# A change to a kernel

A Trainium2 kernel in raw Bass. Each change is traced through the code before it is run; then its result is given, and at the end why.

## The inputs

The reference program's inputs, by name, type and shape:

~~~text
x: float32 [2048, 256]
adj: float32 [2048, 2048]
L0_gnn_Wq: float32 [256, 2048]
L0_gnn_Wk: float32 [256, 2048]
L0_gnn_Wv: float32 [256, 2048]
L0_gnn_Wout: float32 [2048, 256]
L1_gnn_W1: float32 [256, 64]
L1_gnn_W2: float32 [64, 64]
L1_gnn_W3: float32 [256, 64]
L1_gnn_U1: float32 [2, 256, 256]
L1_gnn_U2: float32 [2, 256, 256]
L1_gnn_U3: float32 [2, 256, 256]
L1_gnn_gamma: float32 [256]
L1_gnn_beta: float32 [256]
L2_gnn_W: float32 [256, 256]
L2_gnn_b: float32 [256]
L3_gnn_weight: float32 [256, 256]
~~~

## The kernel

This version passes the check below. Parts that the changes do not touch are left out, as marked.

~~~python
from contextlib import ExitStack
import concourse.bass as bass
from concourse import mybir
F32 = mybir.dt.float32
F16 = mybir.dt.float16
BF16 = mybir.dt.bfloat16
I32 = mybir.dt.int32
U32 = mybir.dt.uint32
ALU = mybir.AluOpType
ACT = mybir.ActivationFunctionType
X = mybir.AxisListType.X
ABSMAX = bass.bass_isa.ReduceOp.absmax
ds = bass.ds
P = 128
N, D, HEADS = 2048, 256, 8
T = N // P
KC = D // P
CH = N // (N // HEADS)
ROWS = N // HEADS
BANK = 512
MASKED = -1.0e6
FAR = -2.0 ** 100
H_SCALE = 16.0
P_SCALE = 32768.0
VW_SCALE = 2.0 ** -7
LN_EPS = 1e-5
LO_GAIN = 2048.0
# ... lines 28 to 33 stand in the diff
CLIP = ((0.01, 0.01, 0.2), (0.1,) * 6)
L2_ROOM = 128.0
BELOW_LOW = 0.02
AIM = ((3.0, 4.0, 2.0, 0.0), (3.0,) * 7)
TOP_BITS = float(0x3F802000)
class Chain:
    def __init__(self, engine, sem, base=0):
        self.engine, self.sem, self.base, self.n = engine, sem, base, 0
    def __call__(self, ins):
        self.note(ins)
        self.wait()
    def wait(self):
        self.engine.wait_ge(self.sem, self.base + self.n)
    def note(self, ins):
        self.n += 1
        ins.then_inc(self.sem, 1)
def nodes(ap):
    return ap.rearrange("(q p c) d -> p c q d", q=2, p=P, c=CH)
def permuted(ap):
    return ap.rearrange("p (r c) -> p c r", c=CH)
def in_order(ap):
    return ap.rearrange("d (q p c) -> d c q p", q=2, p=P, c=CH)
def normalize_stats(nc, eng, chain, x, stats, mv):
    for t in range(T):
        chain.note(nc.vector.bn_stats(stats[:, t, :], x[:, t, :]))
    chain.wait()
    for t in range(T):
        chain.note(nc.vector.bn_aggr(mv[:, t, :], stats[:, t, :]))
    chain.wait()
def build(nc, a, out):
    g = ExitStack()
    def sb(stack, name, shape, dt=F32):
        return stack.enter_context(nc.sbuf_tensor(name, shape, dt))
    def ps(stack, name, shape, dt=F32):
        return stack.enter_context(nc.psum_tensor(name, shape, dt))
    with g:
        def phase(run, *args, **kwargs):
            own = []
            def sem(name):
                own.append(nc.alloc_semaphore(name))
                return own[-1]
            run(nc, sb, ps, sem, *args, **kwargs)
            nc.clear_and_free_semaphores(own)
            nc.all_engine_barrier()
        bias_d = nc.dram_tensor("bias_scratch", (T, P, N), F32, kind="Internal").ap()
        at_d = nc.dram_tensor("adjT_scratch", (T, P, 2 * N), F16, kind="Internal").ap()
        x_d = nc.dram_tensor("x_scratch", (P, T, D), F32, kind="Internal").ap()
        acc = sb(g, "acc", [P, T, D])
        ident = sb(g, "ident", [P, P])
        am = sb(g, "am", [P, 4])
        winv = sb(g, "winv", [P, 4])
        sc = sb(g, "sc", [P, 8])
        halfp = sb(g, "halfp", [P, T])
        deg = sb(g, "deg", [P, 2, T])
        row_mask = sb(g, "row_mask", [P, 2, 2 * T])
        scales = sb(g, "scales", [P, 4, T])
        wtop = sb(g, "weight_tops", [P, 8])
        ident16 = sb(g, "ident16", [P, P], BF16)
        gb = sb(g, "gamma_beta", [P, 2, D])
        with ExitStack() as c:
            WH = [sb(c, f"w{n}_hi", [P, KC, N], F16) for n in "qkv"]
# ... lines 95 to 102 stand in the diff
        with ExitStack() as c:
            Y = sb(c, "y", [P, T, D])
            XA = acc
            with ExitStack() as c1:
                w1, w3 = sb(c1, "w1", [P, KC, 64]), sb(c1, "w3", [P, KC, 2, 64])
                w2 = sb(c1, "w2", [64, 2, 64])
                Xp = [sb(c1, f"x_{n}", [P, T, D], F16) for n in ("hi", "lo")]
                Xf = [sb(c1, f"xf_{n}", [P, T, D], F16) for n in ("hi", "lo")]
                Xb = [sb(c1, f"xb_{n}", [P, T, D], F16) for n in ("hi", "lo")]
                QT, KT = sb(c1, "logit_q", [P, N]), sb(c1, "logit_k", [P, N])
                for step in range(2):
                    X_ = (Y, XA)[step]
                    phase(refresh, f"qk{step}", acc if step == 0 else XA, X_, ident, halfp, norm=(step == 0),
                          logits=(w1, w2, w3, QT, KT), raw=[a["L1_gnn_" + w] for w in ("W1", "W2", "W3")], parts=Xp, rows=X_SCALE, first=3 * step)
                    phase(nucleus, f"nuc{step}", QT, KT, Xp, XA, ident,
                          ([a["L1_gnn_U1"][step], a["L1_gnn_U2"][step]] + [a["L1_gnn_U3"][0], a["L1_gnn_U3"][1]] * step, at_d, scales, ident16, Y, sc,
                           Xp, Xf, Xb, step), (w1, w2, w3))
            AT = sb(c, "adjT", [P, T, 2, T, P], F16)
            W3, bb = sb(c, "l3_w", [P, KC, D]), sb(c, "l2_bias", [P, D])
            l2_out, l3_in, l3_out = sb(c, "l2_out", [P, 2, T]), sb(c, "l3_in", [P, T]), sb(c, "l3_out", [P, T])
            Hq = [sb(c, f"h_{n}", [P, T, D], F16) for n in ("hi", "lo")]
# ... lines 124 to 130 stand in the diff
    extremes, largest, powers, w_hi, stats_done = sem("extremes"), sem("largest"), sem("powers"), sem("w_hi"), sem("stats_done")
    rstd_done, aimed, rectified, h_tp, h_hi, h_lo = (sem(s) for s in ("rstd_done", "aimed", "rectified", "h_tp", "h_hi", "h_lo"))
    ident_made = sem("ident_made")
    with ExitStack() as c:
        stage = [sb(c, f"w_stage{n}", [P, KC, N]) for n in range(3)]
        hx = sb(c, "hx", [P, T, D])
        stats, mv = sb(c, "stats", [P, T, 6]), sb(c, "mv", [P, T, 2])
        rstd, minus = sb(c, "rstd", [P, T]), sb(c, "minus_mean", [P, T])
        ext = sb(c, "ext", [P, 8])
        wo = acc
        tp = [ps(c, f"h_tp{n}", [P, BANK]) for n in range(8)]
        block = nc.Block()
        with block:
            @block.sync
            def _(sp):
                sp.dma_start(hx[:, :, :], a["x"].rearrange("(t p) d -> p t d", p=P)).then_inc(x_loaded, 16)
# ... lines 147 to 152 stand in the diff
                                 nodes(a["x"])[:, :, q, :]).then_inc(rest_loaded, 16)
                sp.wait_ge(rest_loaded, 32)
            @block.gpsimd
            def _(pl):
                nc.gpsimd.memset(ident[:, :], 0.0).then_inc(pool, 1)
                pl.wait_ge(pool, 1)
                nc.gpsimd.affine_select(out=ident[:, :], in_=ident[:, :], compare_op=ALU.not_equal, fill=1.0, base=0,
                                        pattern=[[-1, P]], channel_multiplier=1).then_inc(ident_made, 1)
                nc.gpsimd.memset(halfp[:, :], -0.5).then_inc(pool, 1)
                pl.wait_ge(stats_done, 1)
                nc.gpsimd.tensor_scalar(rstd[:, :], mv[:, :, 1], LN_EPS, None, ALU.add).then_inc(pool, 1)
                pl.wait_ge(pool, 3)
                nc.gpsimd.tensor_tensor(rstd[:, :], rstd[:, :], halfp[:, :], ALU.pow).then_inc(rstd_done, 1)
                pl.wait_ge(extremes, 1)
                nc.gpsimd.partition_all_reduce(am[:, :], ext[:, 0:4], P, ABSMAX).then_inc(largest, 1)
            @block.vector
            def _(v):
                link = Chain(v, dve)
                v.wait_ge(x_loaded, 16)
                normalize_stats(nc, v, link, hx, stats, mv)
                nc.vector.memset(ext[:, :], 0.0).then_inc(stats_done, 1)
                def extreme(n):
                    v.wait_ge(w_loaded[n], 16)
                    w = stage[n][:, :, :] if n < 3 else wo[:, :, :]
                    link.note(nc.vector.tensor_reduce(ext[:, 4 + n:5 + n], w, mybir.AxisListType.XY, ALU.max, apply_absolute_value=True))
                def remainder(b):
                    k, t0 = b % KC, b // KC * BANK
                    v.wait_ge(h_hi, b + 1)
                    nc.vector.tensor_tensor(hT_lo[:, k, t0:t0 + BANK], tp[b][:, :], hT_hi[:, k, t0:t0 + BANK],
                                            ALU.subtract).then_inc(h_lo, 1)
                v.wait_ge(rstd_done, 1)
                v.wait_ge(stats_done, 1)
# ... lines 185 to 189 left out
                link.wait()
# ... lines 191 to 195 left out
                nc.vector.reciprocal(winv[:, :], am[:, :]).then_inc(powers, 1)
                link(nc.vector.tensor_scalar(sc[:, 0:1], am[:, 0:1], am[:, 1:2], 2.0 ** -12, ALU.mult, ALU.mult))
                link(nc.vector.tensor_scalar(sc[:, 1:2], sc[:, 0:1], -1.0, None, ALU.mult))
                link(nc.vector.tensor_scalar(sc[:, 4:5], am[:, 2:3], am[:, 3:4], 2.0 ** -12, ALU.mult, ALU.mult))
                link(nc.vector.reciprocal(sc[:, 5:6], sc[:, 0:1]))
                link(nc.vector.tensor_scalar(sc[:, 2:3], sc[:, 5:6], 2.0, None, ALU.mult))
                link(nc.vector.tensor_scalar(sc[:, 3:4], sc[:, 5:6], MASKED, None, ALU.mult))
# ... lines 203 to 205 left out
                for n in range(3):
                    v.wait_ge(w_hi, n + 1)
                    link(nc.vector.scalar_tensor_tensor(out=WL[n][:, :, :], in0=stage[n][:, :, :], scalar=winv[:, n:n + 1],
                                                        in1=WH[n][:, :, :], op0=ALU.mult, op1=ALU.subtract))
            @block.scalar
            def _(s):
                s.wait_ge(aimed, 1)
                for t in range(T):
                    nc.scalar.activation(hx[:, t, :], hx[:, t, :], ACT.Relu, bias=minus[:, t:t + 1], scale=rstd[:, t:t + 1]).then_inc(rectified, 1)
                for b in range(2 * T // 4):
                    k, t0 = b % KC, b // KC * BANK
                    s.wait_ge(h_tp, b + 1)
                    nc.scalar.activation(hT_hi[:, k, t0:t0 + BANK], tp[b][:, :], ACT.Copy).then_inc(h_hi, 1)
                s.wait_ge(powers, 1)
                for n in range(3):
                    nc.scalar.activation(WH[n][:, :, :], stage[n][:, :, :], ACT.Copy, scale=winv[:, n:n + 1]).then_inc(w_hi, 1)
            @block.tensor
            def _(pe):
                pe.wait_ge(ident_made, 1)
                for b in range(2 * T // 4):
                    k, t0 = b % KC, b // KC * 4
                    pe.wait_ge(rectified, t0 + 4)
# ... lines 228 to 244 stand in the diff
        B = [sb(c, f"adj_bias{q}", [P, N]) for q in range(2)]
        AT = [sb(c, f"adjT{q}", [P, 2, T, P], F16) for q in range(2)]
        col = sb(c, "col_parts", [P, T, T])
        TP = [ps(c, f"adj_tp{q}", [P, N]) for q in range(2)]
        FREE = 2
        block = nc.Block()
        with block:
            @block.sync
            def _(sp):
                def store(i, u):
                    n, q, turn = AHEAD * i + u, u % 2, 2 * i + u // 2
                    sp.wait_ge(made, n + 1 + FREE)
                    sp.dma_start(bias_d[ds(n, 1), :, :].rearrange("a p m -> p (a m)"), B[q][:, :]).then_inc(stored[q], 16)
# ... lines 258 to 265 stand in the diff
                for q in range(2):
                    sp.wait_ge(stored[q], 16 * CH + 16)
                    sp.wait_ge(at_stored[q], 16 * CH + 16)
            @block.tensor
            def _(pe):
                with pe.Fori(0, T // AHEAD) as i:
                    for u in range(AHEAD):
                        n, q = AHEAD * i + u, u % 2
                        pe.wait_ge(loaded[u], 16 * i + 16)
                        rows_u = permuted(A[u][:, :])
                        for h in range(2):
                            pe.wait_ge(lo_done, 2 * n + h + 1)
                            for t in range(T // 2 * h, T // 2 * (h + 1)):
                                last = nc.tensor.transpose(TP[q][:, t * P:(t + 1) * P], rows_u[:, t // 2, t % 2 * P:(t % 2 + 1) * P], ident[:, :])
# ... lines 280 to 283 left out
            def _(s):
                def tile(i, u):
                    n, q, turn = AHEAD * i + u, u % 2, 2 * i + u // 2
                    s.wait_ge(loaded[u], 16 * i + 16)
                    s.wait_ge(made, n + 1)
                    nc.scalar.activation(W[q][:, :].rearrange("p (c r) -> p c r", c=CH), permuted(A[u][:, :]), ACT.Copy,
                                         accum_out=deg[:, 0, ds(n, 1)]).then_inc(copied, 1)
                    s.wait_ge(at_stored[q], 16 * turn + 16)
                    for h in range(2):
                        s.wait_ge(tposed, 2 * n + h + 1)
                        nc.scalar.activation(half(AT[q][:, 0, :, :], h), TP[q][:, HALF * h:HALF * (h + 1)], ACT.Copy,
                                             scale=A_SCALE).then_inc(hi_done, 1)
                with s.Fori(0, T // AHEAD - 1) as i:
                    for u in range(AHEAD):
                        tile(i, u)
                        s.wait_ge(copied, AHEAD * i + u + 1)
                        s.dma_start(A[u][:, :], rows[ds(2 * i + 2 + u // 2, 1), u % 2, :, :].rearrange("a p m -> p (a m)")).then_inc(loaded[u], 16)
# ... lines 301 to 303 left out
            def _(v):
# ... lines 305 to 313 left out
                with v.Fori(0, T // AHEAD) as i:
                    for u in range(AHEAD):
# ... lines 316 to 323 left out
                        for h in range(2):
# ... lines 325 to 327 left out
                            nc.vector.scalar_tensor_tensor(out=half(AT[q][:, 1, :, :], h), in0=TP[q][:, HALF * h:HALF * (h + 1)],
                                                           scalar=A_SCALE, in1=half(AT[q][:, 0, :, :], h),
                                                           op0=ALU.mult, op1=ALU.subtract).then_inc(lo_done, 1)
                link = Chain(v, dve)
                v.wait_ge(lo_done, 2 * T + 2 * FREE)
                nc.vector.tensor_reduce(deg[:, 1, :], col[:, :, :], X, ALU.add).then_inc(summed, 1)
# ... lines 334 to 340 left out
def attend(nc, sb, ps, sem, wout, bias_d, acc, ident, winv, sc, WH, WL, hT_hi, hT_lo, row_mask, later):
    (wo_loaded, wo_hi_s, wo_lo_s, proj, proj_hi, bank_free, vw_free, scores, logits_read, bias_loaded, maxed, exped,
     hi_s, lo_s, hi_turned, lo_turned, av_done, av_free, chain, ready) = (sem("att_" + s) for s in (
        "wo_loaded", "wo_hi", "wo_lo", "proj", "proj_hi", "bank_free", "vw_free", "scores", "logits_read", "bias_loaded", "maxed",
        "exped", "hi", "lo", "hi_turned", "lo_turned", "av_done", "av_free", "chain", "ready"))
    a, deg, scales, ident16, halfp, gb, x_d, wtop = later
    raw_here, params_here, vec, bases, powed, ratios, largest, spread, shifted_s = (sem("later_" + s) for s in (
        "raw_weights", "params", "vec", "bases", "powed", "ratios", "largest", "spread", "shifted"))
    SHIFT_RING = 2
    x_stored = [sem(f"x_stored{n}") for n in range(SHIFT_RING)]
    bias_par = [bias_loaded, sem("att_bias_loaded1")]
# ... lines 352 to 354 left out
    with ExitStack() as c:
        VT = [sb(c, f"vT_{n}", [P, KC, N], F16) for n in ("hi", "lo")]
        QT = [sb(c, f"qT_{n}", [P, KC, N], F16) for n in ("hi", "lo")]
        KT = [sb(c, f"kT_{n}", [P, KC, N], F16) for n in ("hi", "lo")]
# ... lines 359 to 366 left out
        minus, spare = sb(c, "minus", [P, 1]), sb(c, "att_spare", [P, 2])
# ... lines 368 to 385 left out
        with block:
            @block.sync
            def _(sp):
                def bias(t, par):
                    sp.dma_start(B[par][:, :], bias_d[ds(t, 1), :, :].rearrange("a p m -> p (a m)")).then_inc(bias_par[par], 16)
                def turned(i, par):
                    sp.wait_ge(hi_s, i + 1)
                    sp.wait_ge(av_done, i - 1 + PT_FREE)
                    sp.sem_inc(ready, 1)
                    sp.dma_start_transpose(PT[par][0][:, :, :], EH[:, :]).then_inc(hi_turned, 16)
                    sp.wait_ge(lo_s, i + 1 + LO_FREE)
                    sp.sem_inc(ready, 1)
# ... lines 398 to 531 left out
            def _(pl):
                pl.wait_ge(bases, 1)
# ... lines 534 to 536 left out
                pl.wait_ge(ratios, 1)
                nc.gpsimd.partition_all_reduce(top[:, 4:7], top[:, 0:3], P, ABSMAX).then_inc(largest, 1)
            @block.scalar
            def _(s):
                def exp(i, par):
# ... lines 542 to 548 left out
                    nc.scalar.activation(EH[:, :], E[par][:, :], ACT.Copy, scale=P_SCALE).then_inc(hi_s, 1)
                def evacuate(h, n):
                    with s.Fori(0, 2) as u:
                        for b in range(4):
                            s.wait_ge(proj, PER_HEAD * h + 8 * n + 4 * u + b + 1)
                            source, to = batch(n, u, b)
                            nc.scalar.activation(to[0], source, ACT.Copy, scale=VW_SCALE if n == 3 else 1.0).then_inc(proj_hi, 1)
                def begin(h):
                    s.wait_ge(wo_loaded, 16 * (h + 1))
                    nc.scalar.activation(WO[0][:, :, :], wo_st[:, :, :], ACT.Copy, scale=winv[:, 3:4]).then_inc(wo_hi_s, 1)
# ... lines 559 to 573 left out
            def _(v):
                nc.vector.memset(minus[:, :], MASKED).then_inc(bank_free, BANKS_FREE)
# ... lines 576 to 728 left out
def onward(nc, sb, ps, sem, a, src, add, shifted_d, at_d, AT, at_here, ident, halfp, gb, scales, wtop, W3, bb, l2_out, l3_in, l3_out, Hq):
    w_loaded, turned_w, copied_w, rows_done, one = (sem("onw_" + s) for s in ("w_loaded", "turned_w", "copied_w", "rows", "one"))
# ... lines 731 to 733 left out
    QUAD = 4
    QUADS = T // QUAD
    ASKS = ((0, 0), (0, 1), (1, 0), (0, 2), (1, 1), (0, 3), (1, 2), (1, 3))
    with ExitStack() as c:
# ... lines 738 to 740 left out
        stats, mv = sb(c, "onw_stats", [P, 2, T, 6]), sb(c, "onw_mv", [P, 2, T, 2])
        rstd, minus = sb(c, "onw_rstd", [P, 2, T]), sb(c, "onw_minus", [P, T])
# ... lines 743 to 751 left out
        with block:
            @block.sync
            def _(sp):
# ... lines 755 to 762 left out
                for t in range(T):
                    sp.dma_start(AT[:, t, :, :, :].rearrange("p x m n -> p (x m n)"), at_d[t, :, :]).then_inc(at_here[t], 16)
            @block.gpsimd
            def _(pl):
                def power(n):
                    x, b = ASKS[n]
                    q = slice(QUAD * b, QUAD * (b + 1))
                    pl.wait_ge(asked, n + 1)
                    nc.gpsimd.tensor_tensor(rstd[:, x, q], rstd[:, x, q], halfp[:, q], ALU.pow).then_inc(powed, 1)
# ... lines 772 to 774 left out
            def _(pe):
# ... lines 776 to 793 left out
                pe.wait_ge(w_loaded, 48)
# ... lines 795 to 806 left out
            def _(s):
                def normal(b):
                    s.wait_ge(aimed, b + 1)
                    for t in range(QUAD * b, QUAD * (b + 1)):
                        nc.scalar.activation(H[:, t, :], add[:, t, :], ACT.Relu, bias=minus[:, t:t + 1], scale=rstd[:, 1, t:t + 1]).then_inc(made, 1)
# ... lines 812 to 817 left out
                def cut(b):
                    if b == 0:
                        s.wait_ge(rows_done, 1)
                    for t in range(QUAD * b, QUAD * (b + 1)):
                        if t % 2 == 0:
                            s.wait_ge(prod_s, t // 2 + 1)
                        nc.scalar.activation(Hq[0][:, t, :], product_of(t), ACT.Copy, scale=l2_in[:, 0, t:t + 1]).then_inc(cut_s, 1)
                        if b:
                            s.wait_ge(lo_s, t - QUAD + 1)
                        nc.scalar.activation(rest[:, t % QUAD, :], product_of(t), ACT.Copy, scale=l2_in[:, 1, t:t + 1]).then_inc(cut_s, 1)
# ... lines 828 to 835 left out
            def _(v):
                link = Chain(v, dve)
                def stats_of(x, b):
                    of = (src, add)[x]
                    tiles = range(QUAD * b, QUAD * (b + 1))
                    for t in tiles:
                        link.note(nc.vector.bn_stats(stats[:, x, t, :], of[:, t, :]))
                    link.wait()
                    for t in tiles:
                        link.note(nc.vector.bn_aggr(mv[:, x, t, :], stats[:, x, t, :]))
                    link.wait()
                    nc.vector.tensor_scalar(rstd[:, x, QUAD * b:QUAD * (b + 1)], mv[:, x, QUAD * b:QUAD * (b + 1), 1], LN_EPS, None,
                                            ALU.add).then_inc(asked, 1)
                def centre(b):
                    for t in range(QUAD * b, QUAD * (b + 1)):
                        link.note(nc.vector.scalar_tensor_tensor(out=src[:, t, :], in0=src[:, t, :], scalar=mv[:, 0, t, 0:1], in1=gb[:, 0, :],
                                                                 op0=ALU.subtract, op1=ALU.mult))
                def onto(b):
                    v.wait_ge(powed, ASKS.index((0, b)) + 1)
                    v.wait_ge(x_here[b], 16)
                    link.wait()
# ... lines 857 to 859 left out
                    link.wait()
# ... lines 861 to 908 left out
def last(nc, sb, ps, sem, AT, at_here, ident, ident16, halfp, W3, bb, acc, spent, Hq, l2_out, l3_in, l3_out, out):
    biased, prod_s, added, asked, powed, aimed, made, tp_s, xt_s, u_s, hi_s, lo_s, sum_s, xs_s, final, stored, dve = (
        sem("last_" + s) for s in ("biased", "product", "added", "asked", "powed", "aimed", "made", "turned", "xT", "weighted", "hi", "lo",
                                   "sum", "xs", "final", "stored", "dve"))
    QUAD = 4
    QUADS = T // QUAD
    EARLY = T - QUAD
    with ExitStack() as c:
# ... lines 917 to 921 left out
        stats, mv = sb(c, "l3_stats", [P, T, 6]), sb(c, "l3_mv", [P, T, 2])
        rstd, minus = sb(c, "l3_rstd", [P, T]), sb(c, "l3_minus", [P, T])
# ... lines 924 to 929 left out
        with block:
            @block.sync
            def _(sp):
                for t in range(T):
                    sp.wait_ge(final, t + 1)
                    sp.dma_start(nodes(out)[:, t // 2, t % 2, :], acc[:, t, :]).then_inc(stored, 16)
                sp.wait_ge(stored, 16 * T)
            @block.gpsimd
            def _(pl):
                def bias(tiles):
                    for t in tiles:
                        nc.gpsimd.tensor_tensor(acc[:, t, :], acc[:, t, :], bb[:, :], ALU.add).then_inc(biased, 1)
                for b in range(QUADS):
# ... lines 943 to 947 left out
                    pl.wait_ge(asked, b + 1)
                    nc.gpsimd.tensor_tensor(rstd[:, q], rstd[:, q], halfp[:, q], ALU.pow).then_inc(powed, 1)
            @block.tensor
            def _(pe):
                def second(t):
                    pe.wait_ge(at_here[t], 16)
# ... lines 954 to 978 left out
                def third(t, tiles):
# ... lines 980 to 984 left out
                    pe.wait_ge(lo_s, tiles[-1] + 1)
# ... lines 986 to 1010 left out
            def _(s):
                for b in range(QUADS):
# ... lines 1013 to 1015 left out
                    for t in range(QUAD * b, QUAD * (b + 1)):
                        nc.scalar.activation(H[b % 2][:, t % QUAD, :], acc[:, t, :], ACT.Relu, bias=minus[:, t:t + 1], scale=rstd[:, t:t + 1]).then_inc(made, 1)
# ... lines 1018 to 1023 left out
                    for t in range(QUAD * b, QUAD * (b + 1)):
                        nc.scalar.activation(Gq[0][:, t, :], product_of(t), ACT.Copy, scale=l3_in[:, t:t + 1]).then_inc(hi_s, 1)
                for t in range(T):
# ... lines 1027 to 1029 left out
                    nc.scalar.activation(xs[:, t % QUAD, :], PR[t % 4][:, 0:D], ACT.Relu, scale=l3_out[:, t:t + 1]).then_inc(xs_s, 1)
            @block.vector
            def _(v):
# ... lines 1033 to 1043 left out
                def aim(b):
                    q = slice(QUAD * b, QUAD * (b + 1))
                    link.wait()
                    nc.vector.tensor_scalar(rstd[:, q], mv[:, q, 1], LN_EPS, None, ALU.add).then_inc(asked, 1)
                    v.wait_ge(powed, b + 1)
                    nc.vector.scalar_tensor_tensor(out=minus[:, q], in0=mv[:, q, 0], scalar=-1.0, in1=rstd[:, q],
                                                   op0=ALU.mult, op1=ALU.mult).then_inc(aimed, 1)
                def remainder(b):
                    for t in range(QUAD * b, QUAD * (b + 1)):
                        v.wait_ge(hi_s, t // 2 * 2 + 2)
                        nc.vector.scalar_tensor_tensor(out=Gq[1][:, t, :], in0=product_of(t), scalar=l3_in[:, t:t + 1], in1=Gq[0][:, t, :],
                                                       op0=ALU.mult, op1=ALU.subtract).then_inc(lo_s, 1)
# ... lines 1056 to 1061 left out
                remainder(QUADS - 1)
                for t in range(T):
                    v.wait_ge(xs_s, t + 1)
                    nc.vector.tensor_tensor(acc[:, t, :], acc[:, t, :], xs[:, t % QUAD, :], ALU.add).then_inc(final, 1)
def refresh(nc, sb, ps, sem, name, src, dst, ident, halfp, norm=False, weight=None, onto=None, logits=None,
            raw=None, parts=None, rows=None, bias=None, lo_gain=None, first=0):
    (stats_done, rstd_done, dve, centred, ready, tp_s, xt_s, prod_s, u_read, q_s, q_read, w_loaded, scaled, biased, w2_s, w2_read, halved) = (
        sem(f"{name}_{s}") for s in ("stats_done", "rstd_done", "dve", "centred", "ready", "turned", "xT", "product", "u_read",
                                     "qk", "qk_read", "w_loaded", "scaled", "biased", "w2", "w2_read", "halved"))
    QUAD = 4
    QUADS = T // QUAD
    turn = weight is not None or logits is not None
# ... lines 1074 to 1079 stand in the diff
            xT = [sb(c, f"{name}_xT{n}", [P, KC, BANK]) for n in range(2)]
            TP = [[ps(c, f"{name}_tp{n}{k}", [P, BANK]) for k in range(KC)] for n in range(2)]
        if weight is not None:
            W = sb(c, name + "_w", [P, KC, D])
            U = [ps(c, f"{name}_u{n}", [P, BANK]) for n in range(2)]
        if logits is not None:
            w1, w2, w3, QT, KT = logits
            Q, K = ps(c, name + "_q", [64, BANK]), ps(c, name + "_k", [P, BANK])
            w2x, w3x = w2[:, :, :].rearrange("p a n -> p (a n)"), w3[:, :, :, :].rearrange("p k a n -> p k (a n)")
        block = nc.Block()
        with block:
            if norm:
                @block.sync
                def _(sp):
                    sp.dma_start(w1[:, :, :], raw[0].rearrange("(k p) n -> p k n", p=P)).then_inc(w_loaded, 16)
                    for n in range(2):
                        sp.dma_start(w3[:, :, n, :], raw[2].rearrange("(k p) n -> p k n", p=P)).then_inc(w_loaded, 16)
                        sp.dma_start(w2[:, n, :], raw[1]).then_inc(w_loaded, 16)
            if weight is not None:
                @block.sync
                def _(sp):
                    sp.dma_start(W[:, :, :], weight.rearrange("(k p) d -> p k d", p=P)).then_inc(w_loaded, 16)
# ... lines 1102 to 1109 stand in the diff
                        nc.gpsimd.tensor_tensor(bias[0][:, t, :], bias[0][:, t, :], bias[1][:, :], ALU.add).then_inc(biased, 1)
            if turn:
                @block.tensor
                def _(pe):
                    def turned(b):
                        if norm:
                            pe.wait_ge(ready, QUAD * b + QUAD)
                        if b >= first + 2:
                            pe.wait_ge(xt_s, KC * (b - first - 1))
                        for k in range(KC):
                            for m in range(QUAD):
                                last = nc.tensor.transpose(TP[b % 2][k][:, m * P:(m + 1) * P], dst[:, QUAD * b + m, k * P:(k + 1) * P], ident[:, :])
# ... lines 1122 to 1139 left out
                    if weight is not None:
                        pe.wait_ge(w_loaded, 16)
                    if norm:
                        pe.wait_ge(halved, 1)
                    for b in range(first, QUADS):
# ... lines 1145 to 1147 left out
                    products(QUADS - 1)
                    if logits is not None:
                        pe.wait_ge(q_read, 2 * (QUADS - first))
                        for b in range(first, QUADS):
                            nc.tensor.matmul(TP[b // 2][b % 2][:, :], w2x, QT[0:64, b * BANK:(b + 1) * BANK],
                                             start=True, stop=True).then_inc(w2_s, 1)
            @block.scalar
            def _(s):
                def turned_copies(b):
                    s.wait_ge(tp_s, b - first + 1)
                    if b >= first + 2:
                        s.wait_ge(prod_s, b - first - 1)
                    for k in range(KC):
                        nc.scalar.activation(xT[b % 2][:, k, :], TP[b % 2][k][:, :], ACT.Copy).then_inc(xt_s, 1)
                if first:
# ... lines 1163 to 1171 stand in the diff
                        for t in range(QUAD * (b - 2), QUAD * (b - 1)):
                            if weight is not None:
                                s.wait_ge(u_read, t + 1)
                            elif norm:
                                s.wait_ge(ready, t + 1)
                            nc.scalar.activation(rest[:, t, :], dst[:, t, :], ACT.Copy,
                                                 scale=rows if isinstance(rows, float) else rows[:, t:t + 1]).then_inc(scaled, 1)
            @block.vector
            def _(v):
                link = Chain(v, dve)
                def read(b):
                    v.wait_ge(prod_s, b - first + 1)
                    if weight is not None:
                        for m in range(QUAD):
                            t, u = QUAD * b + m, U[m // 2][:, m % 2 * D:(m % 2 + 1) * D]
                            if onto is None:
                                nc.vector.tensor_copy(dst[:, t, :], u).then_inc(u_read, 1)
# ... lines 1189 to 1194 left out
                def cut(b):
                    tiles = range(QUAD * b, QUAD * b + QUAD)
                    v.wait_ge(scaled, QUAD * b + QUAD)
                    for t in tiles:
                        link.note(nc.vector.tensor_copy(parts[0][:, t, :], rest[:, t, :]))
                    link.wait()
                    for t in tiles:
                        to = parts[1] if lo_gain is None else rest
                        link.note(nc.vector.tensor_tensor(to[:, t, :], rest[:, t, :], parts[0][:, t, :], ALU.subtract))
                    if lo_gain is not None:
                        link.wait()
# ... lines 1206 to 1220 stand in the diff
                    if parts and b:
                        cut(b - 1)
                if parts:
                    cut(QUADS - 1)
                if logits is not None:
                    for b in range(first, QUADS):
                        v.wait_ge(w2_s, b - first + 1)
                        nc.vector.tensor_copy(QT[:, b * BANK:(b + 1) * BANK], TP[b // 2][b % 2][:, :]).then_inc(w2_read, 1)
def nucleus(nc, sb, ps, sem, name, QT, KT, parts, out, ident, diffusion, next_logits):
    weights, at_d, scales, ident16, y, sc, Xp, Xf, Xb, step = diffusion
    jobs = [(Xp, 2)] if step == 0 else [(Xf, 1), (Xb, 1)]
    (u_loaded, hi_loaded, lo_loaded, s_prod, rsc_s, xs_s, parts_s, rest_cut, s_tp, s_xt, weighted, y_s) = (
        sem(f"{name}_{s}") for s in ("u_loaded", "at_hi", "at_lo", "s_product", "row_scales", "xs", "xs_hi", "xs_lo", "xs_turned",
                                     "xs_T", "weighted", "y"))
    (scores, peaked, exped, masked_s, rs_s, tp_s, hi_s, rest_s, lo_s, prod_s, out_s, minus_made) = (
        sem(f"{name}_{s}") for s in ("scores", "peaked", "exped", "masked", "kept_inverse", "turned", "hi", "rest", "lo", "product",
                                     "out", "minus_made"))
    (asked, flagged, pchain) = (sem(f"{name}_{s}") for s in ("asked", "flagged", "pool_chain"))
    (aimed, summed, hi_used) = (sem(f"{name}_{s}") for s in ("aimed", "summed", "at_hi_used"))
    (c_tp, c_xt, c_prod, c_read, c_done) = (sem(f"{name}_{s}") for s in ("after_tp", "after_xT", "after_product", "after_read", "after"))
    w1, w2, w3 = next_logits
    w2x, w3x = w2[:, :, :].rearrange("p a n -> p (a n)"), w3[:, :, :, :].rearrange("p k a n -> p k (a n)")
# ... lines 1243 to 1245 left out
    with ExitStack() as c:
# ... lines 1247 to 1252 left out
        minus16 = sb(c, name + "_minus", [P, P], BF16)
# ... lines 1254 to 1284 left out
        SP = L[1][:, 3 * BANK:4 * BANK]
# ... lines 1286 to 1289 left out
        DIFFUSED = ((10, 13, T), (5, 9, 13))[step]
# ... lines 1291 to 1294 left out
        with block:
            @block.sync
            def _(sp):
                for n, u in enumerate(weights):
                    sp.dma_start(U[:, n, :, :], u.rearrange("(k p) d -> p k d", p=P)).then_inc(u_loaded, 16)
                for t in range(T):
                    if t:
                        sp.wait_ge(hi_used, t)
                    sp.dma_start(AH[:, :, :].rearrange("p m n -> p (m n)"), at_d[t, :, 0:N]).then_inc(hi_loaded, 16)
                    if t:
                        sp.wait_ge(s_prod, len(jobs) * t)
                    sp.dma_start(AL[:, :, :].rearrange("p m n -> p (m n)"), at_d[t, :, N:2 * N]).then_inc(lo_loaded, 16)
            @block.tensor
            def _(pe):
                def product_hi(t, n):
                    rows = jobs[n][0]
# ... lines 1311 to 1321 left out
                def product_lo(t, n):
                    rows = jobs[n][0]
# ... lines 1324 to 1349 left out
                def weigh(t):
# ... lines 1351 to 1357 left out
                    nc.tensor.matmul(WEIGHTED, ident[:, :], y[:, t, :], start=False, stop=True).then_inc(weighted, 1)
# ... lines 1359 to 1378 left out
                def multiply(g, k):
# ... lines 1380 to 1409 left out
                    if k == 0:
                        pe.wait_ge(y_s, DIFFUSED[g])
# ... lines 1412 to 1425 left out
                def after(n):
                    tiles = (2 * n, 2 * n + 1) if step == 0 else (n,)
                    pe.wait_ge(out_s, tiles[-1] + 1)
# ... lines 1429 to 1436 left out
                    if step:
                        for k in range(KC):
                            nc.tensor.matmul(TP[1][:, 0:D], cT[:, k * P:(k + 1) * P], U[:, 3, k, :], start=(k == 0), stop=False)
                        nc.tensor.matmul(TP[1][:, 0:D], ident[:, :], y[:, n, :], start=False, stop=True).then_inc(c_prod, 1)
# ... lines 1441 to 1514 left out
            def _(s):
                def rows_of(t):
# ... lines 1517 to 1521 left out
                    for n in range(2):
                        o = (n if step else 0) * D
                        nc.scalar.activation(xs[:, t % RING, n, :], SUMS[t % 2][:, o:o + D], ACT.Copy, scale=rsc[:, n, t:t + 1]).then_inc(xs_s, 1)
                    if step == 0:
                        s.wait_ge(xs_s, 2 * t + 2)
                        for n, part in enumerate((Xf, Xb)):
                            nc.scalar.activation(part[0][:, t, :], xs[:, t % RING, n, :], ACT.Copy,
                                                 scale=X_SCALE if n == 0 else sc[:, 6:7]).then_inc(parts_s, 1)
# ... lines 1530 to 1537 left out
                def results(tiles, follows):
                    for t in tiles:
                        if follows:
                            turned_rows(t - 1)
                        rows_of(t)
                        if follows:
                            weighted_rows(t - 1)
                        follows = True
# ... lines 1546 to 1553 left out
                def sums(g, n):
# ... lines 1555 to 1557 left out
                    for k in range(G):
                        tile = e[:, g % 2, k, 0:N]
                        for x, (rule, to) in enumerate(((ACT.Relu, excess), (ACT.Sign, signs))):
# ... lines 1561 to 1563 left out
                            nc.scalar.activation(aside[x], tile, rule, bias=minus_t[:, k:k + 1], scale=1.0, accum_out=to[:, k:k + 1]).then_inc(summed, 1)
                    s.wait_ge(summed, before + 2 * G)
                def halves(g, k):
                    i = G * g + k
                    for q in range(4):
                        to = [PT[x][:, 4 * q:4 * q + 4, :].rearrange("p a b -> p (a b)") for x in range(2)]
                        s.wait_ge(tp_s, 4 * i + q + 1)
                        nc.scalar.activation(to[0], TP[0], ACT.Copy, scale=P_SCALE).then_inc(hi_s, 1)
                        s.wait_ge(rest_s, 4 * i + q + 1)
                        nc.scalar.activation(to[1], TP[1], ACT.Copy, scale=P_SCALE).then_inc(lo_s, 1)
                def product(g, k):
# ... lines 1575 to 1577 left out
                    nc.scalar.activation(out[:, i, :], PR[k % 2], ACT.Copy, scale=rs[:, i:i + 1]).then_inc(out_s, 1)
# ... lines 1579 to 1592 left out
                def last_halves(k):
                    i = LAST + k
                    for q in range(4):
                        s.wait_ge(tp_s, 4 * i + q + 1)
                        nc.scalar.activation(PT[0][:, 4 * q:4 * q + 4, :].rearrange("p a b -> p (a b)"), L[0][:, q * BANK:(q + 1) * BANK], ACT.Copy,
                                             scale=P_SCALE).then_inc(hi_s, 1)
                for k in range(G):
                    exp(0, k)
                BESIDE = (range(0, 1), range(1, 2), range(2, 3), range(3, G if step else DIFFUSED[0]))
                for k in range(G):
                    exp(1, k)
                    results(BESIDE[k], k > 0)
                if step:
                    sums(1, 0)
                    results(range(G, G + 1), True)
                    sums(1, 1)
                last_result(DIFFUSED[0] - 1)
                if step:
                    sums(1, 2)
                for k in range(G):
                    halves(0, k)
                    exp(2, k)
# ... lines 1615 to 1622 stand in the diff
                last_result(DIFFUSED[1] - 1)
                for n in AFTER[0]:
                    after(n)
                for k in range(G):
                    halves(1, k)
                    exp(3, k)
# ... lines 1629 to 1636 stand in the diff
                last_result(DIFFUSED[2] - 1)
                for n in AFTER[1]:
                    after(n)
                for k in range(G):
                    halves(2, k)
                    product(2, k)
                if DIFFUSED[2] < T:
                    results(range(DIFFUSED[2], T), False)
                    last_result(T - 1)
# ... lines 1646 to 1657 left out
            def _(pl):
                link = Chain(pl, pchain)
                def spread(n):
                    pl.wait_ge(asked, n)
# ... lines 1662 to 1666 left out
            def _(v):
# ... lines 1668 to 1682 left out
                def begin(g, tiles):
# ... lines 1684 to 1687 left out
                    v.wait_ge(exped, G * g + tiles[-1] + 1)
# ... lines 1689 to 1742 left out
                def rest_parts(*tiles):
                    for t in tiles:
                        v.wait_ge(parts_s, 2 * t + 2)
                        for r, part in enumerate((Xf, Xb)):
                            nc.vector.scalar_tensor_tensor(out=part[1][:, t, :], in0=xs[:, t % RING, r, :], scalar=X_SCALE if r == 0 else sc[:, 6:7],
                                                           in1=part[0][:, t, :], op0=ALU.mult, op1=ALU.subtract).then_inc(rest_cut, 1)
# ... lines 1749 to 1771 left out
                def look_tiles(g, ks, behind={}):
# ... lines 1773 to 1778 left out
                    tiles = range(ks.start, ks.stop)
# ... lines 1780 to 1798 left out
                def ask_any(rows, n=0):
                    if rows.free_size() > 1:
                        nc.vector.tensor_reduce(ask[:, n:n + 1], rows, X, ALU.max).then_inc(asked, 1)
                    else:
                        nc.vector.tensor_copy(ask[:, n:n + 1], rows).then_inc(asked, 1)
                def answered(n):
                    v.wait_ge(flagged, n)
                def copies(ks):
                    tiles = range(ks.start, ks.stop)
# ... lines 1808 to 1902 left out
                def last_rests(k):
                    i = LAST + k
                    for q in range(4):
                        v.wait_ge(hi_s, 4 * i + q + 1)
                        nc.vector.scalar_tensor_tensor(out=PT[1][:, 4 * q:4 * q + 4, :].rearrange("p a b -> p (a b)"),
                                                       in0=L[0][:, q * BANK:(q + 1) * BANK], scalar=P_SCALE,
                                                       in1=PT[0][:, 4 * q:4 * q + 4, :].rearrange("p a b -> p (a b)"),
                                                       op0=ALU.mult, op1=ALU.subtract).then_inc(lo_s, 1)
# ... lines 1911 to 1913 left out
                nc.vector.tensor_scalar(minus16[:, :], ident[:, :], -1.0 / P_SCALE, None, ALU.mult).then_inc(minus_made, 1)
# ... lines 1915 to 2063 left out
def kernel(**inputs):
# ... lines 2065 to 2070 left out
    for name in _INS:
        a = _np.ascontiguousarray(inputs[name])
        arrays[f"in_{name}_dram"] = a
        args[name] = nc.dram_tensor(f"in_{name}_dram", a.shape, _mybir.dt.from_np(a.dtype), kind="ExternalInput").ap()
# ... lines 2075 to 2078 left out
~~~

## The check

Each version is built for the chip and then run in the instruction-level simulator with its race detector on. The run must end, and the outputs must be finite and agree with the reference within bounds. A version can fail by a data race, a semaphore race, a deadlock, NaN or inf, wrong values, a read of memory that it has not written, or a refusal by the build. The simulator fills memory that was never written with NaN and refuses most reads of bytes that still belong to an earlier tile.

## Change 1, to the kernel above

~~~diff
--- before.py
+++ after.py
@@ -28,6 +28,7 @@
 A_SCALE = 64.0
 X_SCALE = 1024.0
 P_NUC = 0.9
+ADJ_AHEAD = 4
 G = 4
 CUTS = (4, 7)
 FIRST_AT = (0.475, 0.3)
@@ -95,8 +96,12 @@
             WL = [sb(c, f"w{n}_lo", [P, KC, N], F16) for n in "qkv"]
             hT_hi = sb(c, "hT_hi", [P, KC, N], F16)
             hT_lo = sb(c, "hT_lo", [P, KC, N], F16)
-            phase(setup, a, bias_d, acc, ident, am, winv, sc, halfp, WH, WL, hT_hi, hT_lo)
-            phase(adjacency, a["adj"], bias_d, at_d, sc, ident, deg, row_mask)
+            with ExitStack() as c1:
+                rows_here = [nc.alloc_semaphore(f"adj_rows_here{u}") for u in range(ADJ_AHEAD)]
+                rows = [sb(c1, f"adj_rows{u}", [P, N]) for u in range(ADJ_AHEAD)]
+                phase(setup, a, bias_d, acc, ident, am, winv, sc, halfp, WH, WL, hT_hi, hT_lo, rows, rows_here)
+                phase(adjacency, a["adj"], bias_d, at_d, sc, ident, deg, row_mask, rows, rows_here)
+                nc.clear_and_free_semaphores(rows_here)
             phase(attend, a["L0_gnn_Wout"], bias_d, acc, ident, winv, sc, WH, WL, hT_hi, hT_lo, row_mask,
                   (a, deg, scales, ident16, halfp, gb, x_d, wtop))
         at_here = [nc.alloc_semaphore(f"adjT_here{t}") for t in range(T)]
@@ -124,7 +129,9 @@
             phase(onward, a, Y, acc, x_d, at_d, AT, at_here, ident, halfp, gb, scales, wtop, W3, bb, l2_out, l3_in, l3_out, Hq)
             phase(last, AT, at_here, ident, ident16, halfp, W3, bb, acc, Y, Hq, l2_out, l3_in, l3_out, out)
         nc.clear_and_free_semaphores(at_here)
-def setup(nc, sb, ps, sem, a, bias_d, acc, ident, am, winv, sc, halfp, WH, WL, hT_hi, hT_lo):
+def adjacency_rows(adj):
+    return adj.rearrange("(q p c) m -> c q p m", q=2, p=P, c=CH)
+def setup(nc, sb, ps, sem, a, bias_d, acc, ident, am, winv, sc, halfp, WH, WL, hT_hi, hT_lo, adj_rows, adj_here):
     w_loaded = [sem(f"{w}_loaded") for w in ("wq", "wk", "wv", "wout")]
     x_loaded, rest_loaded = sem("x_loaded"), sem("rest_loaded")
     dve, pool = sem("setup_dve"), sem("setup_pool")
@@ -147,6 +154,8 @@
                 for n, w in enumerate(("Wq", "Wk", "Wv")):
                     sp.dma_start(stage[n][:, :, :], a["L0_gnn_" + w].rearrange("(k p) n -> p k n", p=P)).then_inc(w_loaded[n], 16)
                 sp.dma_start(wo[:, :, :], a["L0_gnn_Wout"].rearrange("(t p) d -> p t d", p=P)).then_inc(w_loaded[3], 16)
+                for u in range(ADJ_AHEAD):
+                    sp.dma_start(adj_rows[u][:, :], adjacency_rows(a["adj"])[u // 2, u % 2, :, :]).then_inc(adj_here[u], 16)
                 sp.wait_ge(extremes, 1)
                 for q in range(2):
                     sp.dma_start(acc[:, :, :].rearrange("p (c q) d -> p c q d", q=2)[:, :, q, :],
@@ -228,17 +237,15 @@
                     for t in range(4):
                         last = nc.tensor.transpose(tp[b][:, t * P:(t + 1) * P], hx[:, t0 + t, k * P:(k + 1) * P], ident[:, :])
                     last.then_inc(h_tp, 1)
-def adjacency(nc, sb, ps, sem, adj, bias_d, at_d, sc, ident, deg, row_mask):
-    loaded = [sem(f"adj_loaded{u}") for u in range(4)]
+def adjacency(nc, sb, ps, sem, adj, bias_d, at_d, sc, ident, deg, row_mask, A, loaded):
     (copied, zeroed, made, dve, tposed, hi_done, lo_done, summed) = (
         sem("adj_" + s) for s in ("copied", "zeroed", "made", "dve", "tposed", "hi", "lo", "summed"))
     stored = [sem(f"bias_stored{q}") for q in range(2)]
     at_stored = [sem(f"at_stored{q}") for q in range(2)]
-    rows = adj.rearrange("(q p c) m -> c q p m", q=2, p=P, c=CH)
-    AHEAD = 4
+    rows = adjacency_rows(adj)
+    AHEAD = ADJ_AHEAD
     HALF = N // 2
     with ExitStack() as c:
-        A = [sb(c, f"adj_rows{u}", [P, N]) for u in range(AHEAD)]
         W = [sb(c, f"adj_permuted{q}", [P, N]) for q in range(2)]
         E = sb(c, "adj_zero", [P, N])
         count = sb(c, "adj_count", [P, T])
@@ -258,8 +265,6 @@
                     sp.wait_ge(lo_done, 2 * n + 2 + 2 * FREE)
                     sp.dma_start(at_d[ds(n, 1), :, :].rearrange("a p m -> p (a m)"),
                                  AT[q][:, :, :, :].rearrange("p x m n -> p (x m n)")).then_inc(at_stored[q], 16)
-                for u in range(AHEAD):
-                    sp.dma_start(A[u][:, :], rows[u // 2, u % 2, :, :]).then_inc(loaded[u], 16)
                 with sp.Fori(0, T // AHEAD) as i:
                     for u in range(AHEAD):
                         store(i, u)
@@ -1074,6 +1079,7 @@
     with ExitStack() as c:
         if norm:
             stats, mv, rstd = sb(c, name + "_stats", [P, T, 6]), sb(c, name + "_mv", [P, T, 2]), sb(c, name + "_rstd", [P, T])
+            minus = sb(c, name + "_minus", [P, T])
         if parts:
             rest = sb(c, name + "_rest", [P, T, D])
         if turn:
@@ -1102,8 +1108,10 @@
             @block.gpsimd
             def _(pl):
                 if norm:
-                    pl.wait_ge(stats_done, 1)
-                    nc.gpsimd.tensor_tensor(rstd[:, :], rstd[:, :], halfp[:, :], ALU.pow).then_inc(rstd_done, 1)
+                    for b in range(QUADS):
+                        q = slice(QUAD * b, QUAD * (b + 1))
+                        pl.wait_ge(stats_done, b + 1)
+                        nc.gpsimd.tensor_tensor(rstd[:, q], rstd[:, q], halfp[:, q], ALU.pow).then_inc(rstd_done, 1)
                 if bias is not None:
                     for t in range(T):
                         pl.wait_ge(centred, t + 1)
@@ -1163,9 +1171,9 @@
                     turned_copies(first)
                 for b in range(QUADS + 2):
                     if norm and b < QUADS:
+                        s.wait_ge(centred, b + 1)
                         for t in range(QUAD * b, QUAD * b + QUAD):
-                            s.wait_ge(centred, t + 1)
-                            nc.scalar.activation(dst[:, t, :], dst[:, t, :], ACT.Relu).then_inc(ready, 1)
+                            nc.scalar.activation(dst[:, t, :], src[:, t, :], ACT.Relu, bias=minus[:, t:t + 1], scale=rstd[:, t:t + 1]).then_inc(ready, 1)
                     if turn and not first and 1 <= b <= QUADS:
                         turned_copies(b - 1)
                     if parts and b >= 2:
@@ -1206,15 +1214,28 @@
                         for t in tiles:
                             link.note(nc.vector.tensor_scalar(parts[1][:, t, :], rest[:, t, :], lo_gain, None, ALU.mult))
                 if norm:
-                    normalize_stats(nc, v, link, src, stats, mv)
-                    nc.vector.tensor_scalar(rstd[:, :], mv[:, :, 1], LN_EPS, None, ALU.add).then_inc(stats_done, 1)
-                    v.wait_ge(rstd_done, 1)
-                    for t in range(T):
-                        nc.vector.tensor_scalar(dst[:, t, :], src[:, t, :], mv[:, t, 0:1], rstd[:, t:t + 1],
-                                                ALU.subtract, ALU.mult).then_inc(centred, 1)
-                        if t == 0:
-                            v.wait_ge(w_loaded, 16 * 5)
-                            nc.vector.tensor_scalar(w3[:, :, :, :], w3[:, :, :, :], 0.5, None, ALU.mult).then_inc(halved, 1)
+                    def stats_of(b):
+                        tiles = range(QUAD * b, QUAD * (b + 1))
+                        for t in tiles:
+                            link.note(nc.vector.bn_stats(stats[:, t, :], src[:, t, :]))
+                        link.wait()
+                        for t in tiles:
+                            link.note(nc.vector.bn_aggr(mv[:, t, :], stats[:, t, :]))
+                        link.wait()
+                        q = slice(QUAD * b, QUAD * (b + 1))
+                        nc.vector.tensor_scalar(rstd[:, q], mv[:, q, 1], LN_EPS, None, ALU.add).then_inc(stats_done, 1)
+                    def centre(b):
+                        q = slice(QUAD * b, QUAD * (b + 1))
+                        v.wait_ge(rstd_done, b + 1)
+                        nc.vector.scalar_tensor_tensor(out=minus[:, q], in0=mv[:, q, 0], scalar=-1.0, in1=rstd[:, q],
+                                                       op0=ALU.mult, op1=ALU.mult).then_inc(centred, 1)
+                    stats_of(0)
+                    v.wait_ge(w_loaded, 16 * 5)
+                    nc.vector.tensor_scalar(w3[:, :, :, :], w3[:, :, :, :], 0.5, None, ALU.mult).then_inc(halved, 1)
+                    for b in range(1, QUADS):
+                        stats_of(b)
+                        centre(b - 1)
+                    centre(QUADS - 1)
                 for b in range(QUADS):
                     if turn and b >= first:
                         read(b)
@@ -1615,8 +1636,8 @@
                     product(0, k)
                 if step:
                     for n in range(BY_SUMS):
+                        results(range(DIFFUSED[0] + n, DIFFUSED[0] + n + 1), n > 0)
                         sums(2, n)
-                        results(range(DIFFUSED[0] + n, DIFFUSED[0] + n + 1), n > 0)
                     results(range(DIFFUSED[0] + BY_SUMS, DIFFUSED[1]), True)
                 else:
                     results(range(DIFFUSED[0], DIFFUSED[1]), False)
@@ -1629,8 +1650,8 @@
                     product(1, k)
                 if step:
                     for n in range(BY_SUMS):
+                        results(range(DIFFUSED[1] + n, DIFFUSED[1] + n + 1), n > 0)
                         sums(3, n)
-                        results(range(DIFFUSED[1] + n, DIFFUSED[1] + n + 1), n > 0)
                     results(range(DIFFUSED[1] + BY_SUMS, DIFFUSED[2]), True)
                 else:
                     results(range(DIFFUSED[1], DIFFUSED[2]), False)
~~~

### Trace

1. Hunks, in order.
 - `ADJ_AHEAD = 4` is added.
 - `rows` (four [128, 2048] F32) and the semaphores `rows_here` move outside `adjacency`. They go to `setup` and `adjacency`, then `nc.clear_and_free_semaphores(rows_here)` follows.
 - `adjacency_rows` is a helper; `setup` gains two parameters.
 - `setup`'s sync queue gains four loads.
 - `adjacency` takes `A, loaded` and loses its allocations and its four initial loads.
 - `refresh` gains `minus` [128, 16]; its power runs per quad on GpSimd.
 - ScalarE in `refresh` normalizes and rectifies in one activation.
 - VectorE in `refresh` makes statistics and `minus` per quad.
 - `nucleus`, step 1: `results` and `sums(2, n)` swap, and likewise `sums(3, n)`.

2. Space. Does `setup` still fit with four more rows? Each row tile is 2048*4 = 8 KiB, so 32 KiB. The three stages are 2*2048*4 = 16 KiB each, 48 KiB; `hx` 16; WH and WL 6*8 = 48; hT 16; `acc` 16. The sum is 176 KiB plus a few KiB of small tiles. The Trainium skill's SBUF page gives about 208 KiB usable, so there is room. In `adjacency` the same 32 KiB was already live.

3. First loads of the rows. Are `A[0..3]` written before the first read? `setup` issues `dma_start(adj_rows[u]...).then_inc(adj_here[u], 16)` for u = 0..3 with `[u // 2, u % 2]`, the indices of the removed loads. Nothing in `setup` reads them or waits on `adj_here`. `adjacency` opens with `wait_ge(loaded[u], 16 * i + 16)`, which is 16 for i = 0, on PE and ScalarE. These semaphores are not in `own`, so `setup`'s clear leaves them alone. The load's bytes are not `setup`'s stage bytes, since `c1` outlives both phases.

4. Later loads. For i = 0 ScalarE issues `rows[ds(2 + u // 2, 1), u % 2]` after `copied`, incrementing to 32. At i = 2 the last reload takes the count to 64, and the last trip i = 3 waits 64. Per row there are 4 increments of 16 and the thresholds are 16, 32, 48, 64; this agrees. Other readers' waits before the reload are untouched: `tile` waits `tposed` to 2n+2.

5. `refresh`, VectorE. `stats_of(0)`: four `bn_stats`, `link.wait()`, four `bn_aggr`, `link.wait()`, then `rstd[:, 0:4]` gets variance plus eps, `stats_done` = 1. Then `w_loaded` 80: 1 + 2*2 = 5 DMAs of 16, which fits. `stats_of(1)` raises `stats_done` to 2, and `centre(0)` waits `rstd_done` 1. The loop ends with `stats_of(3)`, `centre(2)`, `centre(3)`. GpSimd waits 1, 2, 3, 4 in the same order, so neither waits on a later act of the other.

6. Is `rstd` or `mv` read too early? `centre(b)` reads `mv[:, q, 0]`, which the second `link.wait()` of `stats_of(b)` covers, and `rstd[:, q]`, behind `rstd_done`. VectorE's next write goes to another quad's four columns, and GpSimd works on its own quad. ScalarE waits `centred` b+1; that increment sits on the instruction which waited for the power, so `rstd` is ordered through it as well. All operands lie in SBUF, and [128, 4] fp32 is legal for GpSimd and VectorE.

7. Values: relu(x*rstd - mean*rstd) equals the old relu((x - mean)*rstd). The one printed caller with `norm` true has src `acc` and dst `Y`, so nothing overwrites src before it is read. `ready` still counts 16: PE waits 4b+4 and the scaled copy waits t+1. Old `centred` was 16 in total and is now 4; ScalarE's waits 1..4 match. The GpSimd `bias` branch waits `centred` t+1 only with `bias` given, which this call does not pass. A deadlock is therefore not seen here.

8. `nucleus`, step 1. With DIFFUSED[0] = 5, the tiles before are 0..4, and n = 0 now does `results(range(5, 6), False)` then `sums(2, 0)`. `last_result(4)` has finished the previous chain, so `follows=False` is right for n = 0 and n > 0 continues with t-1. Could PE withhold tile 5's product until `sums(2, 0)`? PE's issue order and the waits in `sums` are left out; the printed lines show no such wait. It stays a small unknown.

9. The clear of `rows_here`. What orders it against `attend`? Inside `phase` the order is: run, `nc.clear_and_free_semaphores(own)`, `nc.all_engine_barrier()`. So each clear of a phase's semaphores is followed by a barrier before the next phase. The old `adj_loaded` were in `own` and had that barrier. The new clear stands after `phase(adjacency, ...)` returned, hence after its barrier, and the next line is `phase(attend, ...)` with no barrier printed between. The barrier at `attend`'s end comes too late.

10. Does that matter? The four ids are freed, and `attend` at once allocates twenty `att_` semaphores, nine `later_` ones, two `x_stored` and more. If freed ids are handed out again, some of them belong to `attend`. Its engines begin without waiting for the clear: VectorE opens with `memset(minus...).then_inc(bank_free, BANKS_FREE)`, and other engines load and wait from the start. The Trainium skill's overview says each engine has its own instruction stream, synchronized only through semaphores. The clear is on some engine's stream; a DMA or compute increment elsewhere has no order with it. An increment wiped by the clear, or a stale 64 satisfying a wait, is then possible.

11. Does another line close it? `at_here` is cleared the same way, but at the kernel's end, where nothing reuses the ids. The author's barrier in `phase` would be superfluous if `nc.Block()` ordered entry itself; whether it does, and which ids return first, is not printed.

12. Weighing. The loads, space, `refresh` and its values hold. The one unordered act is the clear of `rows_here` after the last barrier before `attend`, with its ids free for reuse. The forecast is a semaphore race at the start of `attend`; the doubt is an unseen barrier on block entry or an allocator that avoids recent ids.

Verdict before the run: it fails with a semaphore race (chance of passing: 36 in 100).

### Result

The version failed with a semaphore race.

~~~text
SemaphoreRace: SP (I-877) waits for semaphore $102 att_wo_lo >= 1 but is not ordered after Pool (I-872) (cleared it to 0), which can make it false again: on hardware the wait may pass before that, after it, or never.
~~~

## Trying a fix

Steps 9 and 10 found this: the clear of `rows_here` follows adjacency's last barrier. Pool's I-872 clears $102, now `att_wo_lo`, and SP's wait for 1 (I-877) has no order after it. A barrier between that clear and `attend` can supply that order, as `phase` does for its own semaphores.

~~~diff
--- before.py
+++ after.py
@@ -103,4 +103,5 @@
                 phase(adjacency, a["adj"], bias_d, at_d, sc, ident, deg, row_mask, rows, rows_here)
                 nc.clear_and_free_semaphores(rows_here)
+                nc.all_engine_barrier()
             phase(attend, a["L0_gnn_Wout"], bias_d, acc, ident, winv, sc, WH, WL, hT_hi, hT_lo, row_mask,
                   (a, deg, scales, ident16, halfp, gb, x_d, wtop))
~~~

The barrier holds every engine until Pool's clear is done, so each wait and increment of `attend` on a reused number comes after it. It adds no tile and no count. The final clear of `at_here` has no later phase to disturb. What remains is a second fault in `refresh` or in the swapped `results` and `sums`, which the first message may have hidden; the trace found those parts sound except for left-out waits. Chance of passing: 82 in 100.

The patched version passed the check.

The run confirms that a barrier between the clear of `rows_here` and `attend` suffices for the check; the patched version was not run on a chip. The patch cures the fault: the order is real, and the change stays whole. Each engine waits once more before `attend`. Clearing `rows_here` at the kernel's end, beside `at_here`, would also remove this fault if the phases between have enough semaphores without those four. The `refresh` hunks and the swaps passed only together, so none is proven alone.

## Why change 1 failed

The rule comes from the message: a wait must be ordered after a clear that can make it false again, unless the clear is itself ordered after the wait. The passing kernel kept `adj_loaded` in `own`, so the barrier in `phase` followed its clear. The message gives only the new name of the cleared id. It had belonged to `rows_here`: every other clear before `attend` is followed by the barrier in `phase`, and a barrier behind this one clear removed the race.

A chip could be harmed: the Trainium skill's overview page says the engines run in parallel and synchronize only through semaphores, and the message says the wait may pass before, after or never. Not run on a chip.

The trace in hindsight. Steps 9 and 10 decided it, and they hold. Step 10 recounts correctly for the two name tuples and the list: twenty `att_` names, nine `later_` names and two `x_stored`; `att_bias_loaded1`, allocated apart, falls under its "and more".

The result settles step 11's doubts: an id was reused, and no ordering at block entry covered SP's wait. Reuse of ids was a guess until the message. Step 8 rested on left-out lines of `sums` and the PE order; the patched version keeps that swap and passes.

To carry over. When a semaphore is moved out of a phase helper that clears and then barriers, check that a barrier, or some other order, still puts its new clear before every wait and increment on the freed id once that id is allocated again.
